# A change to a kernel

A Trainium2 kernel in raw Bass. Each change is traced through the code before it is run; then its result is given, and at the end why.

## The inputs

From the reference program:

~~~python
kernel_name = 'mk_seq_postln_d1_jaxref_r2_a62a91'
~~~

The reference program's inputs, by name, type and shape:

~~~text
L0_attn_x: float32 [4, 2048, 512]
L0_attn_fwd_log_real: float32 [128]
L0_attn_fwd_imag: float32 [128]
L0_attn_fwd_B_real: float32 [128, 512]
L0_attn_fwd_B_imag: float32 [128, 512]
L0_attn_fwd_C_real: float32 [512, 128]
L0_attn_fwd_C_imag: float32 [512, 128]
L0_attn_fwd_D: float32 [512]
L0_attn_fwd_log_Delta: float32 [128]
L0_attn_bwd_log_real: float32 [128]
L0_attn_bwd_imag: float32 [128]
L0_attn_bwd_B_real: float32 [128, 512]
L0_attn_bwd_B_imag: float32 [128, 512]
L0_attn_bwd_C_real: float32 [512, 128]
L0_attn_bwd_C_imag: float32 [512, 128]
L0_attn_bwd_D: float32 [512]
L0_attn_bwd_log_Delta: float32 [128]
L0_ffn_weight: float32 [512, 512]
~~~

## The kernel

This version passes the check below. Parts that the changes do not touch are left out, as marked.

~~~python
import concourse.bass as bass
from concourse import mybir
from collections import namedtuple
from contextlib import ExitStack
import numpy as np
P = 128
NB, L, H = 4, 2048, 512
T = 512
NK = L // T
HB = H // P
TB = T // P
EPS = 1e-5
LAM_MIN = 1e-6
MAGIC = 12582912.0
TWO_PI = 2 * np.pi
PI_1 = float(np.float32(6.28125))
PI_2 = float(np.float32(TWO_PI - PI_1))
PI_3 = float(np.float32(TWO_PI - PI_1 - PI_2))
PI_DOWN = float(np.nextafter(np.float32(np.pi), np.float32(0)))
F_, B_ = 0, 1
ORDER = (0, 3, 1, 2)
SCANS = (((0, 0), (1, 3), (0, 1), (0, 2)),
         ((1, 1), (0, 3), (1, 0), (0, 2)))
TAIL = ((NB - 1, 1, B_), (NB - 1, 3, F_), (NB - 1, 0, B_))
Half = namedtuple("Half", "visit scan")
def plan():
    halves = []
    for b in range(NB):
        for i in range(NK):
            for d in (F_, B_):
                back, c = SCANS[d][i]
                halves.append(Half((b, ORDER[i], d), (b - back, c, d) if b >= back else None))
    return halves + [Half(None, s) for s in TAIL]
HALVES = plan()
NV = 2 * NB * NK
SCANNED = [h.scan for h in HALVES if h.scan]
NUMBER = {s: n for n, s in enumerate(SCANNED)}
AT = {s: q for q, s in enumerate(h.scan for h in HALVES) if s}
def live(q):
    return HALVES[q].visit is not None and HALVES[q].visit == HALVES[q].scan
def opens(s):
    b, c, d = s
    return NUMBER[s] < NUMBER[(b, c, 1 - d)]
def chunks_by_end():
    out, at = [], 0
    for s in SCANNED:
        if not opens(s):
            at = max(at + 2, AT[s] + 3)
            out.append((s[0], s[1], at))
    return out
FEEDS = chunks_by_end()
PAIRS = {}
# ... lines 53 to 55 left out
END = max(PAIRS)
FEED_OF = {(b_, c_): f_ for f_, (b_, c_, _) in enumerate(FEEDS)}
def slots(spans, n):
    out, held = {}, [-1] * n
    before = {}
    who = [None] * n
    for key, begin, end in spans:
        i = min((k for k in range(n) if held[k] < begin), key=lambda k: held[k])
        out[key], before[key] = i, who[i]
        held[i], who[i] = end, key
    return out, before
V_SLOT, V_BEFORE = slots([(HALVES[q].visit, q, AT[HALVES[q].visit]) for q in range(NV) if not live(q)], 4)
NG = 5
G_SLOT, G_BEFORE = slots([((s[0], s[1]), AT[s] + 1, FEEDS[FEED_OF[(s[0], s[1])]][2])
                          for s in SCANNED if opens(s)], NG)
SECONDS = [s for s in SCANNED if not opens(s)]
SECOND = {s: k for k, s in enumerate(SECONDS)}
FIRST_B = min(n for n, s in enumerate(SCANNED) if s[2] == B_)
SECOND_OF = {s[0:2]: s for s in SECONDS}
W = 2 * P
LEAD = min(PAIRS)
TAIL_AT = NV - 1
ALONE = len(HALVES) + 1
Y_AT = {n: AT[s] + 1 for n, s in enumerate(SCANNED)}
Y_AT[0], Y_AT[2] = 3, 6
Y_OF = {q: n for n, q in Y_AT.items()}
def feed_set(q):
    if q <= TAIL_AT:
        return 2
    if q < ALONE:
        return 0 if (q - TAIL_AT) % 2 else 2
    return (1, 0, 2)[(q - ALONE) % 3]
STEP_OF = {p: q for q, p in PAIRS.items()}
SET_BEFORE = {}
for p_ in sorted(STEP_OF):
    SET_BEFORE[p_] = max((o for o in range(p_) if feed_set(STEP_OF[o]) == feed_set(STEP_OF[p_])), default=None)
def feed_bank(pf, pu, pair, k):
    i = feed_set(STEP_OF[pair])
    return pf[:, k, :] if i == 2 else pu[:, i, k, :]
def scan_banks(q):
    if q > TAIL_AT:
        return 1
    d = HALVES[q].scan[2]
    return 1 - d if beside(q) else d
def beside(q):
    return LEAD <= q <= TAIL_AT and not live(q)
def build(nc, x_d, bt_d, ct_d, wt_d, d_d, par_d, out_d):
    f32, f32r = mybir.dt.float32, mybir.dt.float32r
    ALU = mybir.AluOpType
    ACT = mybir.ActivationFunctionType
    ctx = ExitStack()
    with ctx:
        def sb(name, shape, dt=f32):
            return ctx.enter_context(nc.sbuf_tensor(name, [P] + shape, dt))
        def sem(name):
            return ctx.enter_context(nc.semaphore(name))
        x_a = sb("x_a", [HB, T])
        x_b = sb("x_b", [2, HB, T])
        x_hi = sb("x_hi", [HB, T], f32r)
        x_lo = sb("x_lo", [HB, T], f32r)
        bt_hi = sb("bt_hi", [HB, 4, P], f32r)
        bt_lo = sb("bt_lo", [HB, 4, P], f32r)
        ct_hi = sb("ct_hi", [4, H], f32r)
        ct_lo = sb("ct_lo", [4, H], f32r)
# ... lines 120 to 150 left out
        pu = ctx.enter_context(nc.psum_tensor("pu", [P, 2, 2, T], f32))
        py = ctx.enter_context(nc.psum_tensor("py", [P, 2, T], f32))
        pf = ctx.enter_context(nc.psum_tensor("pf", [P, 2, T], f32))
# ... lines 154 to 170 left out
        u_done = sem("u_done")
        in_products, rotated = sem("in_products"), sem("rotated")
        scanned, out_products = sem("scanned"), sem("out_products")
        st_ready, carried = sem("st_ready"), sem("carried")
        st_hi_ready, st_lo_ready = sem("st_hi_ready"), sem("st_lo_ready")
        seeded, y_done, gelu_ready, added = sem("seeded"), sem("y_done"), sem("gelu_ready"), sem("added")
# ... lines 177 to 184 left out
        phase = g[:, 0, :, :].rearrange("p (d c) t -> p d c t", d=2)
        bt_raw = g[:, 1, :, :].rearrange("p h (c q) -> p h c q", c=4)
        ct_raw = g[:, 2, :, :]
        wt_raw = g[:, 3, :, :]
# ... lines 189 to 193 left out
        log_re_delta, lambda_im = par[:, 0:4], par[:, 4:6]
        exps = sb("exps", [4])
        minus_re, delta = exps[:, 0:2], exps[:, 2:4]
        e_const = sb("e_const", [4])
        pairs = sb("pairs", [13, 2])
        (exponent, theta, turns, th_lo, lam_re, lam_im, is_small, keep, modulus, temp, lr, li,
         first_cos) = (pairs[:, i, :] for i in range(13))
        first_phase = sb("first_phase", [2, 2])
        first_sin = sb("first_sin", [2])
        gain = sb("gain", [3, 2])
        abs_sum, half_scale = sb("abs_sum", [1]), sb("half_scale", [1])
        minus_half_scale = sb("minus_half_scale", [1])
        def scan_of(q):
            return HALVES[q].scan if 0 <= q < len(HALVES) else None
        x_hi_2, x_lo_2 = (t[:, :, :, :].rearrange("p s h w -> p (s h w)").rearrange("p (h t) -> p h t", h=HB)
                          for t in (s_hi, s_lo))
        SECOND_HOME = (2, 4)
        def x_raw(i):
            return x_b[:, i, :, :] if i < 2 else x_a[:, :, :]
        def x_split(i):
            return (x_hi_2, x_lo_2) if i in SECOND_HOME else (x_hi[:, :, :], x_lo[:, :, :])
        def visit_before(i):
            return max((k for k in range(1, i) if (k in SECOND_HOME) == (i in SECOND_HOME)), default=None)
        def part(i, e):
            return 2 * (i - 1) + e + 1
        def splits(q):
            if q < LEAD:
                return {0: 2, 2: 3, 6: 4, 8: 5}.get(q)
            return (q + 1) // 2 if q % 2 and q + 1 < NV and (q + 1) // 2 > (LEAD - 1) // 2 + 1 else None
        block = ctx.enter_context(nc.Block())
        @block.sync
        def _(sp):
            def load_for_visit(i):
                b, k = divmod(i, NK)
                for e in range(2):
                    if i > 2:
                        sp.wait_ge(x_lo_ready, part(i - 1, e))
                    h = slice(2 * e, 2 * e + 2)
                    sp.dma_start(x_raw(i)[:, h, :], x_d[NK * b + ORDER[k], :, h, :])\
                      .then_inc(x_first[i][e] if i < 2 else xa_loaded[e], 16)
            def load_for_scan(n):
                b, c, _ = SCANNED[n]
                if n == 2:
                    sp.wait_ge(u_done, 2)
                if n == 3:
                    sp.wait_ge(x_lo_ready, part(1, 1))
                if n >= 2:
                    sp.wait_ge(seeded, HB * (n - 1))
                    if opens(SCANNED[n - 2]):
                        sp.wait_ge(added, 2 * (n - 1))
                sp.dma_start(x_b[:, n % 2, :, :], x_d[NK * b + c]).then_inc(xb_loaded[n % 2], 16)
            def store(pair):
                f, half = divmod(pair, 2)
                b, c, _ = FEEDS[f]
                for k in range(2):
                    t = 2 * half + k
                    if pair == PAIRS[END] and k == 1:
                        sp.wait_ge(last_ready, 1)
                    else:
                        sp.wait_ge(final_ready, 2 * pair + k + 1)
                    sp.dma_start(out_d[NK * b + c, P * t:P * t + P, :], res[:, t, :]).then_inc(stored[t], 16)
            sp.dma_start(par[:, :], par_d).then_inc(par_loaded, 16)
            sp.dma_start(bt_raw[:, :, 0:2, :], bt_d[:, :, 0:2, :]).then_inc(bt_loaded[F_], 16)
            load_for_visit(0)
            sp.dma_start(bt_raw[:, :, 2:4, :], bt_d[:, :, 2:4, :]).then_inc(bt_loaded[B_], 16)
            sp.dma_start(ct_raw, ct_d).then_inc(out_weights_loaded, 16)
            sp.dma_start(d_sb[:, :, :], d_d).then_inc(out_weights_loaded, 16)
            load_for_visit(1)
            sp.dma_start(wt_raw, wt_d).then_inc(wt_loaded, 16)
            load_for_visit(2)
            for q in range(END + 1):
                if scan_of(q) and q <= TAIL_AT and NUMBER[scan_of(q)] >= 2:
                    load_for_scan(NUMBER[scan_of(q)])
                if scan_of(q + 1) and q >= TAIL_AT:
                    load_for_scan(NUMBER[scan_of(q + 1)])
                if splits(q) and splits(q) + 1 < NB * NK:
                    load_for_visit(splits(q) + 1)
                if q in PAIRS:
                    store(PAIRS[q])
            for t in range(TB):
                sp.wait_ge(stored[t], 16 * len(FEEDS))
        @block.tensor
        def _(pe):
            def u_products(q, blocks):
                i, d = divmod(q, 2)
                hi, lo = x_split(i)
                if blocks[0] == 0:
                    if q >= 2:
                        pe.wait_ge(rotated, q - 1)
                        if scan_of(q - 2) and not beside(q - 2):
                            pe.wait_ge(st_ready, NUMBER[scan_of(q - 2)] + 1)
                        if beside(q - 1):
                            pe.wait_ge(st_ready, NUMBER[scan_of(q - 1)] + 1)
                    if i == 1:
                        pe.wait_ge(bt_hi_ready, d + 1)
                for h in blocks:
                    e = h // 2
                    if i == 0:
                        if h == 0:
                            pe.wait_ge(bt_loaded[d], 16)
                        if d == F_ and h % 2 == 0:
                            pe.wait_ge(x_first[0][e], 16)
                        for c in range(2):
                            mm = nc.tensor.matmul(pu[:, d, c, :], bt_raw[:, h, 2 * d + c, :], x_raw(0)[:, h, :],
                                                  start=(h == 0), stop=(h == HB - 1))
                        continue
                    if d == F_ and h % 2 == 0:
                        pe.wait_ge(x_hi_ready, part(i, e))
                    for c in range(2):
                        nc.tensor.matmul(pu[:, d, c, :], bt_hi[:, h, 2 * d + c, :], hi[:, h, :],
                                         start=(h == 0), stop=False)
                    if i == 1 and h == 0:
                        pe.wait_ge(bt_lo_ready, d + 1)
                    for c in range(2):
                        nc.tensor.matmul(pu[:, d, c, :], bt_lo[:, h, 2 * d + c, :], hi[:, h, :],
                                         start=False, stop=False)
                    if d == F_ and h % 2 == 0:
                        pe.wait_ge(x_lo_ready, part(i, e))
                    for c in range(2):
                        mm = nc.tensor.matmul(pu[:, d, c, :], bt_hi[:, h, 2 * d + c, :], lo[:, h, :],
                                              start=False, stop=(h == HB - 1))
                    if d == B_ and h == 1:
                        mm.then_inc(x_used, 1)
                if blocks[-1] == HB - 1:
                    mm.then_inc(u_done, 1)
            def y_products(n, e):
                d = SCANNED[n][2]
                if n == 0 and e == 0:
                    pe.wait_ge(ct_hi_ready, 1)
                    pe.wait_ge(ct_lo_ready, 1)
                if n == FIRST_B and e == 0:
                    pe.wait_ge(ct_hi_ready, 2)
                    pe.wait_ge(ct_lo_ready, 2)
                pe.wait_ge(st_hi_ready, n + 1)
                for k in range(2):
                    h = 2 * e + k
                    pe.wait_ge(seeded, HB * n + h + 1)
                    for c in range(2):
                        nc.tensor.matmul(py[:, k, :], ct_hi[:, 2 * d + c, P * h:P * h + P], st_hi[:, c, :],
                                         start=False, stop=False, skip_group_check=True)
                        nc.tensor.matmul(py[:, k, :], ct_lo[:, 2 * d + c, P * h:P * h + P], st_hi[:, c, :],
                                         start=False, stop=False, skip_group_check=True)
                pe.wait_ge(st_lo_ready, n + 1)
                for k in range(2):
                    h = 2 * e + k
                    for c in range(2):
                        mm = nc.tensor.matmul(py[:, k, :], ct_hi[:, 2 * d + c, P * h:P * h + P], st_lo[:, c, :],
                                              start=False, stop=(c == 1), skip_group_check=True)
                mm.then_inc(y_done, 1)
            def transposes(pair):
                pe.wait_ge(r_ready, pair + 1)
                if pair == 0:
                    pe.wait_ge(ident_ready, 2)
                    pe.wait_ge(wc_ready, HB)
                before = SET_BEFORE[pair]
                if before is not None:
                    pe.wait_ge(final_ready, 2 * before + 2)
                elif feed_set(STEP_OF[pair]) < 2:
                    last = max(q for q in range(STEP_OF[pair]) if scan_of(q)
                               and scan_banks(q) == feed_set(STEP_OF[pair]))
                    pe.wait_ge(st_ready, NUMBER[scan_of(last)] + 1)
                for k in range(2):
                    bank = feed_bank(pf, pu, pair, k)
                    for h in range(HB):
                        mm = nc.tensor.matmul(bank[:, P * h:P * h + P], r[:, h, P * k:P * k + P], ident[:, :],
                                              start=(h == 0), stop=False, is_transpose=True, skip_group_check=True)
                    mm.then_inc(t_done, 1)
            def feed_forward(pair, k):
                bank = feed_bank(pf, pu, pair, k)
                if k == 0:
                    pe.wait_ge(s_hi_ready, pair + 1)
                if pair > PAIRS[TAIL_AT]:
                    pe.wait_ge(r_stats, 2 * (pair - PAIRS[TAIL_AT]) - 1 + k)
                else:
                    pe.wait_ge(summed_up, 2 * pair + k + 1)
                for h in range(HB):
                    nc.tensor.matmul(bank, s_hi[:, pair % 2, h, P * k:P * k + P], wc[:, h, :],
                                     start=False, stop=False, skip_group_check=True)
                if k == 0:
                    pe.wait_ge(s_lo_ready, pair + 1)
                for h in range(HB):
                    mm = nc.tensor.matmul(bank, s_lo[:, pair % 2, h, P * k:P * k + P], wc[:, h, :],
                                          start=False, stop=(h == HB - 1), skip_group_check=True)
                mm.then_inc(ff_done, 1)
            def warm_up():
                pe.wait_ge(over_h_ready, 1)
                for _ in range(20):
                    nc.tensor.matmul(pf[:, 1, 0:P], over_h[:, :], over_h[:, :], start=True, stop=True)
            def prime():
                pe.wait_ge(bt_hi_ready, 1)
                for k in range(2):
                    nc.tensor.matmul(py[:, k, :], bt_hi[:, 0, 0, :], bt_hi[:, 0:2, 0:2, :], start=True, stop=True)\
                      .then_inc(primed, 1)
            def mean_setup():
                pe.wait_ge(abs_sums, 1)
                pe.wait_ge(over_h_ready, 1)
                nc.tensor.matmul(pf[:, 0, 0:1], over_h[:, :], abs_sum[:, :], start=True, stop=True)\
                  .then_inc(mean_abs, 1)
            def row_means_setup():
                pe.wait_ge(ternary_ready, 1)
                for h in range(HB):
                    mm = nc.tensor.matmul(pf[:, 1, :], over_h[:, :], ternary[:, h, :],
                                          start=(h == 0), stop=(h == HB - 1))
                mm.then_inc(row_means, 1)
            first, second, whole = range(0, 2), range(2, HB), range(HB)
            warm_up()
            u_products(0, whole)
            for q in range(LEAD):
                n = Y_OF.get(q)
                if n is None:
                    u_products(q + 1, whole)
                else:
                    u_products(q + 1, first)
                    y_products(n, 0)
                    u_products(q + 1, second)
                    y_products(n, 1)
                if q == 0:
                    prime()
                if q == 1:
                    mean_setup()
                if q == 6:
                    row_means_setup()
            for q in range(LEAD, TAIL_AT):
                transposes(PAIRS[q])
                y_products(Y_OF[q], 0)
                feed_forward(PAIRS[q], 0)
                feed_forward(PAIRS[q], 1)
                y_products(Y_OF[q], 1)
                u_products(q + 1, whole)
            transposes(PAIRS[TAIL_AT])
            for q in range(TAIL_AT, ALONE):
                y_products(Y_OF[q], 0)
                feed_forward(PAIRS[q], 0)
# ... lines 427 to 435 left out
        def _(act):
            def weights_high(d):
                act.wait_ge(bt_loaded[d], 16)
                c = slice(2 * d, 2 * d + 2)
                nc.scalar.activation(bt_hi[:, :, c, :], bt_raw[:, :, c, :], ACT.Copy).then_inc(bt_hi_ready, 1)
            def first_turn():
                act.wait_ge(theta_ready, 1)
                nc.scalar.activation(first_sin[:, :], first_phase[:, 0, :], ACT.Sin)
                nc.scalar.activation(first_cos, first_phase[:, 1, :], ACT.Sin, scale=-1.0).then_inc(first_sincos, 1)
            def tables(d):
                act.wait_ge(phase_ready, d + 1)
                nc.scalar.activation(tab[:, d, 1, :], phase[:, d, 0, :], ACT.Sin)
                nc.scalar.activation(tab[:, d, 0, :], phase[:, d, 1, :], ACT.Sin, scale=-1.0).then_inc(sincos_ready, 1)
            def out_weights_parts(d):
                act.wait_ge(out_weights_loaded, 32)
                act.wait_ge(gain_ready, 1)
                part = ct_part[d]
                for i, (c, f) in enumerate(((0, 0), (0, 1), (1, 1), (1, 2))):
                    op = nc.scalar.activation(part[:, i, :], ct_raw[:, 2 * d + c, :], ACT.Identity,
                                              scale=gain[:, f, d:d + 1])
                op.then_inc(ct_scaled, 1)
            def out_weights_high(d):
                act.wait_ge(ct_turned, d + 1)
                c = slice(2 * d, 2 * d + 2)
                nc.scalar.activation(ct_hi[:, c, :], ct_raw[:, c, :], ACT.Copy).then_inc(ct_hi_ready, 1)
            def abs_setup():
                act.wait_ge(wt_loaded, 16)
                act.wait_ge(sincos_ready, 2)
                nc.scalar.activation(g[:, 0, :, :], wt_raw, ACT.Abs, accum_out=abs_sum[:, :]).then_inc(abs_sums, 1)
            def x_high(i, e):
                if i < 2:
                    act.wait_ge(x_first[i][e], 16)
                else:
                    act.wait_ge(xa_loaded[e], 16 * (i - 1))
                last = visit_before(i)
                if last is not None and e == 0:
                    act.wait_ge(x_used, last)
                elif last is not None:
                    act.wait_ge(u_done, 2 * last + 2)
                h = slice(2 * e, 2 * e + 2)
                nc.scalar.activation(x_split(i)[0][:, h, :], x_raw(i)[:, h, :], ACT.Copy).then_inc(x_hi_ready, 1)
            def states_high(n):
                if n:
                    act.wait_ge(y_done, 2 * n)
                act.wait_ge(st_ready, n + 1)
                nc.scalar.activation(st_hi[:, :, :], st[:, :, :], ACT.Copy).then_inc(st_hi_ready, 1)
                b, _, d = SCANNED[n]
                edge = T - 1 if d == F_ else 0
                nc.scalar.activation(carry[:, d, b % 2, :], st[:, :, edge], ACT.Copy).then_inc(carried, 1)
            def seeds(n, e):
                d = SCANNED[n][2]
                if n < 2:
                    act.wait_ge(x_first[n][0], 16)
                    act.wait_ge(x_first[n][1], 16)
                else:
                    act.wait_ge(xb_loaded[n % 2], 16 * (n // 2))
                if n == 0 and e == 0:
                    act.wait_ge(primed, 2)
                    act.wait_ge(out_weights_loaded, 32)
                else:
                    act.wait_ge(gelu_ready, 2 * n + e)
                for k in range(2):
                    h = 2 * e + k
                    nc.scalar.activation(py[:, k, :], x_b[:, n % 2, h, :], ACT.Identity,
                                         scale=d_sb[:, d, h:h + 1]).then_inc(seeded, 1)
            def gelu(n, e):
                s = SCANNED[n]
                key = s[0:2]
                if opens(s):
                    before = G_BEFORE[key]
                    if e == 0 and before is not None:
                        act.wait_ge(s_lo_ready, 2 * FEED_OF[before] + 2)
                        act.wait_ge(r_ready, 2 * FEED_OF[before] + 2)
                    elif e == 0 and G_SLOT[key] >= 3:
                        act.wait_ge(ternary_ready, 1)
                    dst = g[:, G_SLOT[key], 2 * e:2 * e + 2, :]
                else:
                    if SECOND[s]:
                        act.wait_ge(added, 2 * NUMBER[SECONDS[SECOND[s] - 1]] + e + 1)
                    dst = g2[:, e, :, :]
                act.wait_ge(y_done, 2 * n + e + 1)
                nc.scalar.activation(dst, py[:, :, :], ACT.Gelu).then_inc(gelu_ready, 1)
            def summed(pair):
                f, e = divmod(pair, 2)
                key = FEEDS[f][0:2]
                act.wait_ge(added, 2 * NUMBER[SECOND_OF[key]] + 2)
                return g[:, G_SLOT[key], :, W * e:W * e + W]
            def scaled(pair):
                if pair == 0:
                    act.wait_ge(scale_ready, 1)
                else:
                    act.wait_ge(t_done, 2 * pair)
                nc.scalar.activation(r[:, :, :], summed(pair), ACT.Identity, scale=inv_scale[:, 0:1]).then_inc(r_ready, 1)
            def high(pair):
                if pair >= 2:
                    act.wait_ge(ff_done, 2 * (pair - 1))
                else:
                    act.wait_ge(u_done, 2 * SECOND_HOME[-1] + 2)
                nc.scalar.activation(s_hi[:, pair % 2, :, :], summed(pair), ACT.Copy).then_inc(s_hi_ready, 1)
            def sums(pair):
# ... lines 536 to 539 left out
                for k in range(2):
                    tile = 2 * pair + k
                    act.wait_ge(t_done, tile + 1)
                    nc.scalar.activation(square[:, k, :], feed_bank(pf, pu, pair, k), ACT.Square,
                                         accum_out=square_sum[:, k:k + 1]).then_inc(squared, 1)
                    nc.scalar.activation(copied[:, k, :], feed_bank(pf, pu, pair, k), ACT.Copy,
                                         accum_out=plain_sum[:, pair % 2, k:k + 1]).then_inc(summed_up, 1)
                act.wait_ge(squared, 2 * pair + 2)
# ... lines 548 to 550 left out
            def final(pair):
                act.wait_ge(shift_ready, pair + 1)
                for k in range(1 if pair == PAIRS[END] else 2):
                    tile = 2 * pair + k
                    if tile >= TB:
                        act.wait_ge(stored[tile % TB], 16 * (tile // TB))
                    nc.scalar.activation(res[:, tile % TB, :], feed_bank(pf, pu, pair, k), ACT.Identity,
                                         bias=shift[:, k:k + 1], scale=rstd[:, k:k + 1]).then_inc(final_ready, 1)
            first_turn()
            weights_high(F_)
            weights_high(B_)
            tables(F_)
            tables(B_)
            x_high(1, 0)
            x_high(1, 1)
            out_weights_parts(F_)
            out_weights_parts(B_)
            abs_setup()
            out_weights_high(F_)
            for q in range(LEAD):
                n = Y_OF.get(q)
                if n is not None:
                    gelu(n, 0)
                    seeds(n, 1)
                if splits(q):
                    x_high(splits(q), 0)
                    x_high(splits(q), 1)
                if scan_of(q):
                    states_high(NUMBER[scan_of(q)])
                if n is not None:
                    gelu(n, 1)
                if q == 0:
                    seeds(0, 0)
                elif q + 1 in Y_OF and Y_OF[q + 1]:
                    seeds(Y_OF[q + 1], 0)
                if q == 1:
                    out_weights_high(B_)
            scaled(PAIRS[LEAD])
            high(PAIRS[LEAD])
            for q in range(LEAD, TAIL_AT + 1):
                n = Y_OF[q]
                if splits(q):
                    x_high(splits(q), 0)
                sums(PAIRS[q])
                gelu(n, 0)
                seeds(n, 1)
                if splits(q):
                    x_high(splits(q), 1)
                scaled(PAIRS[q + 1])
                high(PAIRS[q + 1])
                states_high(n + 1)
                gelu(n, 1)
                seeds(n + 1, 0)
                final(PAIRS[q])
            for q in range(TAIL_AT + 1, ALONE):
# ... lines 606 to 612 left out
                gelu(n, 1)
                if scan_of(q):
                    seeds(n + 1, 0)
                    states_high(n + 1)
            scaled(PAIRS[ALONE + 1])
            for q in range(ALONE, END + 1):
# ... lines 619 to 625 left out
        def _(pool):
            count = [0]
            def link(ins):
                count[0] += 1
                ins.then_inc(pool_step, 1)
                pool.wait_ge(pool_step, count[0])
# ... lines 632 to 636 left out
            def tt(out, a, b_, op):
                link(nc.gpsimd.tensor_tensor(out, a, b_, op))
            def ts(out, a, s1, s2, op1, op2=None):
                link(nc.gpsimd.tensor_scalar(out, a, s1, s2, op1, op2) if op2 else
                     nc.gpsimd.tensor_scalar(out, a, s1, s2, op1))
            def constants_setup():
                nc.gpsimd.memset(ident[:, :], 0.0).then_inc(ident_ready, 1)
                pool.wait_ge(ident_ready, 1)
                nc.gpsimd.affine_select(out=ident[:, :], in_=ident[:, :], compare_op=ALU.not_equal, fill=1.0,
                                        base=0, pattern=[[-1, P]], channel_multiplier=1).then_inc(ident_ready, 1)
# ... lines 647 to 660 left out
            def decay_setup():
                pool.wait_ge(exponent_ready, 1)
                nc.gpsimd.tensor_tensor(rho[:, :], e_const[:, 0:2], exponent, ALU.pow).then_inc(decay_ready, 1)
# ... lines 664 to 680 left out
            def weights_low(d):
                pool.wait_ge(bt_hi_ready, d + 1)
                c = slice(2 * d, 2 * d + 2)
                nc.gpsimd.tensor_tensor(bt_lo[:, :, c, :], bt_raw[:, :, c, :], bt_hi[:, :, c, :].bitcast(f32),
                                        ALU.subtract).then_inc(bt_lo_ready, 1)
            def out_weights_low(d):
                pool.wait_ge(ct_hi_ready, d + 1)
                c = slice(2 * d, 2 * d + 2)
                nc.gpsimd.tensor_tensor(ct_lo[:, c, :], ct_raw[:, c, :], ct_hi[:, c, :].bitcast(f32),
                                        ALU.subtract).then_inc(ct_lo_ready, 1)
            def x_low(i, e):
                pool.wait_ge(x_hi_ready, part(i, e))
                h = slice(2 * e, 2 * e + 2)
                hi, lo = x_split(i)
                nc.gpsimd.tensor_tensor(lo[:, h, :], x_raw(i)[:, h, :], hi[:, h, :].bitcast(f32),
                                        ALU.subtract).then_inc(x_lo_ready, 1)
            def out_weights_turn(d):
                pool.wait_ge(ct_scaled, d + 1)
                nc.gpsimd.tensor_tensor(ct_raw[:, 2 * d:2 * d + 2, :], ct_part[d][:, 0:2, :], ct_part[d][:, 2:4, :],
                                        ALU.add).then_inc(ct_turned, 1)
            def states_low(n):
                pool.wait_ge(st_hi_ready, n + 1)
                nc.gpsimd.tensor_tensor(st_lo[:, :, :], st[:, :, :], st_hi[:, :, :].bitcast(f32),
                                        ALU.subtract).then_inc(st_lo_ready, 1)
            def norm_factors(pair):
                pool.wait_ge(var_ready, pair + 1)
                if pair:
                    pool.wait_ge(final_ready, 2 * pair)
                nc.gpsimd.tensor_tensor(rstd[:, :], var[:, :], minus_half[:, :], ALU.pow).then_inc(rstd_ready, 1)
                pool.wait_ge(rstd_ready, pair + 1)
                nc.gpsimd.tensor_tensor(shift[:, :], neg_mean[:, :], rstd[:, :], ALU.mult).then_inc(shift_ready, 1)
            def sum_low(pair):
                f, e = divmod(pair, 2)
                pool.wait_ge(s_hi_ready, pair + 1)
                nc.gpsimd.tensor_tensor(s_lo[:, pair % 2, :, :], g[:, G_SLOT[FEEDS[f][0:2]], :, W * e:W * e + W],
                                        s_hi[:, pair % 2, :, :].bitcast(f32), ALU.subtract).then_inc(s_lo_ready, 1)
            def add(n, e):
                s = SCANNED[n]
                h = slice(2 * e, 2 * e + 2)
                total = g[:, G_SLOT[s[0:2]], h, :]
                pool.wait_ge(gelu_ready, 2 * n + e + 1)
                if opens(s):
                    other = x_b[:, n % 2, h, :]
                else:
                    pool.wait_ge(added, 2 * NUMBER[(s[0], s[1], 1 - s[2])] + e + 1)
                    other = g2[:, e, :, :]
                nc.gpsimd.tensor_tensor(total, total, other, ALU.add).then_inc(added, 1)
            decay_setup()
            modulus_setup()
            gain_setup()
            pool.wait_ge(phase_ready, 2)
            weights_low(F_)
            weights_low(B_)
            x_low(1, 0)
            x_low(1, 1)
            out_weights_turn(F_)
            constants_setup()
            out_weights_turn(B_)
            for q in range(LEAD):
                n = Y_OF.get(q)
                if n is not None:
                    add(n, 0)
                if splits(q):
                    x_low(splits(q), 0)
                    x_low(splits(q), 1)
                if scan_of(q):
                    states_low(NUMBER[scan_of(q)])
                if n is not None:
                    add(n, 1)
                if q == 0:
                    out_weights_low(F_)
                if q == 1:
                    out_weights_low(B_)
            sum_low(PAIRS[LEAD])
            for q in range(LEAD, ALONE):
                n = Y_OF[q]
                if splits(q):
                    x_low(splits(q), 0)
                add(n, 0)
                if splits(q):
                    x_low(splits(q), 1)
                sum_low(PAIRS[q + 1])
                if q <= TAIL_AT:
                    norm_factors(PAIRS[q])
                if scan_of(q):
                    states_low(n + 1)
                if q > TAIL_AT:
                    norm_factors(PAIRS[q])
# ... lines 769 to 774 left out
        def _(dve):
            count = [0]
            def link(ins):
                count[0] += 1
                ins.then_inc(setup_step, 1)
                dve.wait_ge(setup_step, count[0])
            V = nc.vector
            def tables_setup():
# ... lines 783 to 803 left out
                link(V.tensor_tensor(th_lo, theta, th_hi[:, :].bitcast(f32), ALU.subtract))
                for d in (F_, B_):
                    ph, q = phase[:, d, 0, :], phase[:, d, 1, :]
                    link(V.tensor_scalar(ph, jv[:, d, :], th_hi[:, d:d + 1].bitcast(f32), None, ALU.mult))
# ... lines 808 to 811 left out
                    link(V.scalar_tensor_tensor(out=ph, in0=jv[:, d, :], scalar=th_lo[:, d:d + 1], in1=ph,
                                                op0=ALU.mult, op1=ALU.add))
                    link(V.tensor_scalar(ph, ph, PI_DOWN, -PI_DOWN, ALU.min, ALU.max))
                    link(V.scalar_tensor_tensor(out=q, in0=ph, scalar=-1.0, in1=ph, op0=ALU.mult, op1=ALU.max))
                    V.tensor_scalar(q, q, float(np.pi / 2), None, ALU.subtract).then_inc(phase_ready, 1)
                    if d == F_:
                        dve.wait_ge(modulus_ready, 1)
                        V.reciprocal(modulus, modulus).then_inc(inverse_ready, 1)
            def thresholds_setup():
                dve.wait_ge(mean_abs, 1)
                link(V.tensor_scalar(scale[:, :], pf[:, 0, 0:1], 1.0 / H, EPS, ALU.mult, ALU.max))
                link(V.tensor_scalar(half_scale[:, :], scale[:, :], 0.5, None, ALU.mult))
                link(V.tensor_scalar(minus_half_scale[:, :], scale[:, :], -0.5, None, ALU.mult))
                link(V.reciprocal(inv_scale[:, :], scale[:, :]))
                V.tensor_scalar(eps_2[:, :], inv_scale[:, :], inv_scale[:, 0:1], EPS * EPS, ALU.mult, ALU.mult)\
                 .then_inc(scale_ready, 1)
            def ternary_setup():
                link(V.tensor_scalar(below, wt_raw, minus_half_scale[:, :], None, ALU.is_lt))
                V.scalar_tensor_tensor(out=ternary, in0=wt_raw, scalar=half_scale[:, 0:1], in1=below,
                                       op0=ALU.is_gt, op1=ALU.subtract).then_inc(ternary_ready, 1)
            def centre_setup():
                dve.wait_ge(row_means, 1)
                for h in range(HB):
                    V.tensor_tensor(wc[:, h, :], ternary[:, h, :], pf[:, 1, :], ALU.subtract).then_inc(wc_ready, 1)
            def wide(d, c):
                return tab[:, d, c:c + 1, :].to_broadcast([P, 2, T])
            def rotate_in(q):
                visit = HALVES[q].visit
                d = visit[2]
                u = pu[:, d, :, :]
                if q < 2:
                    dve.wait_ge(sincos_ready, q + 1)
                if q:
                    dve.wait_ge(rotated, q)
                    o = q if beside(q) else q - 1
                    if scan_of(o):
                        dve.wait_ge(st_ready, NUMBER[scan_of(o)] + 1)
                dve.wait_ge(u_done, q + 1)
                V.tensor_tensor(prod[:, :, :], u, wide(d, 0), ALU.mult)
                V.tensor_tensor(u, u, wide(d, 1), ALU.mult).then_inc(in_products, 1)
                dve.wait_ge(in_products, q + 1)
                if live(q):
                    re, im = u[:, 1, :], u[:, 0, :]
                else:
                    re, im = (v[:, V_SLOT[visit], c, :] for c in range(2))
                V.tensor_tensor(re, prod[:, 0, :], u[:, 1, :], ALU.add)
                V.tensor_tensor(im, prod[:, 1, :], u[:, 0, :], ALU.subtract).then_inc(rotated, 1)
            def scan(q):
                b, c, d = s = HALVES[q].scan
                dve.wait_ge(rotated, q if beside(q) else min(q + 1, NV))
                if NUMBER[s]:
                    dve.wait_ge(st_ready, NUMBER[s])
                begins = c == (0 if d == F_ else NK - 1)
                if not begins:
                    before = (b, c - 1, F_) if d == F_ else (b, c + 1, B_)
                    dve.wait_ge(carried, NUMBER[before] + 1)
                if q == 0:
                    dve.wait_ge(decay_ready, 1)
                for k in range(2):
                    z = pu[:, scan_banks(q), 1 - k, :]
                    xs = z if live(q) else v[:, V_SLOT[s], k, :]
                    if d == B_:
                        z, xs = z[:, ::-1], xs[:, ::-1]
                    init = 0.0 if begins else carry[:, d, b % 2, k:k + 1]
                    op = V.tensor_tensor_scan(z, rho[:, d:d + 1].to_broadcast([P, T]), xs, init, ALU.mult, ALU.add)
                op.then_inc(scanned, 1)
            def turn_out(q):
                n = NUMBER[HALVES[q].scan]
                d = HALVES[q].scan[2]
                u = pu[:, scan_banks(q), :, :]
                dve.wait_ge(scanned, n + 1)
                V.tensor_tensor(prod[:, :, :], u, wide(d, 0), ALU.mult)
                V.tensor_tensor(u, u, wide(d, 1), ALU.mult).then_inc(out_products, 1)
            def states_out(q):
                n = NUMBER[HALVES[q].scan]
                u = pu[:, scan_banks(q), :, :]
                dve.wait_ge(out_products, n + 1)
                if n:
                    dve.wait_ge(st_lo_ready, n)
                    dve.wait_ge(carried, n)
                V.tensor_tensor(st[:, 0, :], prod[:, 1, :], u[:, 0, :], ALU.subtract)
                V.tensor_tensor(st[:, 1, :], prod[:, 0, :], u[:, 1, :], ALU.add).then_inc(st_ready, 1)
            def rotate_out(q):
                turn_out(q)
                states_out(q)
            def result_stats(pair):
                for k in range(2):
                    tile = 2 * pair + k
                    dve.wait_ge(ff_done, tile + 1)
                    V.bn_stats(stats[:, k, :], feed_bank(pf, pu, pair, k)).then_inc(w_stats, 1)
                for k in range(2):
                    dve.wait_ge(w_stats, 2 * pair + k + 1)
# ... lines 904 to 916 left out
            def sum_stats(pair):
                late = pair - PAIRS[TAIL_AT] - 1
                for k in range(2):
                    dve.wait_ge(t_done, 2 * pair + k + 1)
                    V.bn_stats(stats_r[:, k, :], feed_bank(pf, pu, pair, k)).then_inc(r_stats, 1)
                for k in range(2):
                    dve.wait_ge(r_stats, 2 * late + k + 1)
                    op = V.bn_aggr(mv_r[:, k, :], stats_r[:, k, :])
                op.then_inc(r_moments, 1)
                dve.wait_ge(r_moments, late + 1)
                V.tensor_scalar(r_var[:, pair % 2, :], mv_r[:, :, 1], EPS, eps_2[:, 0:1], ALU.mult, ALU.add)\
                 .then_inc(r_term, 1)
            def tile_stats(pair, k):
                dve.wait_ge(ff_done, 2 * pair + k + 1)
                V.bn_stats(stats[:, k, :], feed_bank(pf, pu, pair, k)).then_inc(w_stats, 1)
            def variance(pair):
                for k in range(2):
                    dve.wait_ge(w_stats, 2 * pair + k + 1)
                    op = V.bn_aggr(mv[:, k, :], stats[:, k, :])
                op.then_inc(w_moments, 1)
                dve.wait_ge(w_moments, pair + 1)
                dve.wait_ge(r_term, pair - PAIRS[TAIL_AT])
                dve.wait_ge(shift_ready, pair)
                V.tensor_scalar(neg_mean[:, :], mv[:, :, 0], -1.0, None, ALU.mult)
                V.tensor_scalar(var[:, 0:1], mv[:, 0, 1:2], r_var[:, pair % 2, 0:1], None, ALU.add)
                V.tensor_scalar(var[:, 1:2], mv[:, 1, 1:2], r_var[:, pair % 2, 1:2], None, ALU.add)\
                 .then_inc(var_ready, 1)
            def final(pair, k):
                tile = 2 * pair + k
                dve.wait_ge(shift_ready, pair + 1)
                dve.wait_ge(stored[tile % TB], 16 * (tile // TB))
                V.tensor_scalar(res[:, tile % TB, :], feed_bank(pf, pu, pair, k), rstd[:, k:k + 1], shift[:, k:k + 1],
                                ALU.mult, ALU.add).then_inc(last_ready, 1)
            tables_setup()
            for q in range(LEAD):
                rotate_in(q)
                if scan_of(q):
                    scan(q)
                    rotate_out(q)
                if q == 2:
                    thresholds_setup()
                if q == 5:
                    ternary_setup()
                if q == 8:
                    centre_setup()
            for q in range(LEAD, TAIL_AT + 1):
                if live(q):
                    rotate_in(q)
                    scan(q)
                    rotate_out(q)
                else:
                    scan(q)
                    rotate_out(q)
                    rotate_in(q)
                result_stats(PAIRS[q])
            for q in range(TAIL_AT + 1, ALONE):
                sum_stats(PAIRS[q])
                if scan_of(q):
                    scan(q)
                    turn_out(q)
                tile_stats(PAIRS[q], 0)
                if scan_of(q):
                    states_out(q)
                tile_stats(PAIRS[q], 1)
# ... lines 981 to 989 left out
def kernel(**inputs):
# ... lines 991 to 1007 left out
    args = [nc.dram_tensor(f"{n}_dram", v.shape, _mybir.dt.from_np(v.dtype), kind="ExternalInput").ap()
            for n, v in arrays.items()]
    out = nc.dram_tensor("out_dram", (NB * NK, T, H), _mybir.dt.float32, kind="ExternalOutput").ap()
# ... lines 1011 to 1014 left out
~~~

## The check

Each version is built for the chip and then run in the instruction-level simulator with its race detector on. The run must end, and the outputs must be finite and agree with the reference within bounds. A version can fail by a data race, a semaphore race, a deadlock, NaN or inf, wrong values, a read of memory that it has not written, or a refusal by the build. The simulator fills memory that was never written with NaN and refuses most reads of bytes that still belong to an earlier tile.

## Change 1, to the kernel above

~~~diff
--- before.py
+++ after.py
@@ -77,7 +77,7 @@
 TAIL_AT = NV - 1
 ALONE = len(HALVES) + 1
 Y_AT = {n: AT[s] + 1 for n, s in enumerate(SCANNED)}
-Y_AT[0], Y_AT[2] = 3, 6
+Y_AT[0], Y_AT[1], Y_AT[2] = 4, 5, 6
 Y_OF = {q: n for n, q in Y_AT.items()}
 def feed_set(q):
     if q <= TAIL_AT:
@@ -95,8 +95,14 @@
 def scan_banks(q):
     if q > TAIL_AT:
         return 1
+    if live(q):
+        return in_banks(q)
     d = HALVES[q].scan[2]
     return 1 - d if beside(q) else d
+def in_banks(q):
+    return {2: 2, 3: 0, 4: 1, 5: 2}.get(q, q % 2)
+def in_banks_before(q):
+    return max((o for o in range(q) if in_banks(o) == in_banks(q)), default=None)
 def beside(q):
     return LEAD <= q <= TAIL_AT and not live(q)
 def build(nc, x_d, bt_d, ct_d, wt_d, d_d, par_d, out_d):
@@ -203,6 +209,8 @@
         gain = sb("gain", [3, 2])
         abs_sum, half_scale = sb("abs_sum", [1]), sb("half_scale", [1])
         minus_half_scale = sb("minus_half_scale", [1])
+        def banks(i):
+            return pf[:, :, :] if i == 2 else pu[:, i, :, :]
         def scan_of(q):
             return HALVES[q].scan if 0 <= q < len(HALVES) else None
         x_hi_2, x_lo_2 = (t[:, :, :, :].rearrange("p s h w -> p (s h w)").rearrange("p (h t) -> p h t", h=HB)
@@ -218,7 +226,7 @@
             return 2 * (i - 1) + e + 1
         def splits(q):
             if q < LEAD:
-                return {0: 2, 2: 3, 6: 4, 8: 5}.get(q)
+                return {2: 3, 6: 4, 8: 5}.get(q)
             return (q + 1) // 2 if q % 2 and q + 1 < NV and (q + 1) // 2 > (LEAD - 1) // 2 + 1 else None
         block = ctx.enter_context(nc.Block())
         @block.sync
@@ -261,6 +269,7 @@
             load_for_visit(1)
             sp.dma_start(wt_raw, wt_d).then_inc(wt_loaded, 16)
             load_for_visit(2)
+            load_for_visit(3)
             for q in range(END + 1):
                 if scan_of(q) and q <= TAIL_AT and NUMBER[scan_of(q)] >= 2:
                     load_for_scan(NUMBER[scan_of(q)])
@@ -277,11 +286,13 @@
             def u_products(q, blocks):
                 i, d = divmod(q, 2)
                 hi, lo = x_split(i)
+                out = banks(in_banks(q))
                 if blocks[0] == 0:
-                    if q >= 2:
-                        pe.wait_ge(rotated, q - 1)
-                        if scan_of(q - 2) and not beside(q - 2):
-                            pe.wait_ge(st_ready, NUMBER[scan_of(q - 2)] + 1)
+                    o = in_banks_before(q)
+                    if o is not None:
+                        pe.wait_ge(rotated, o + 1)
+                        if scan_of(o) and not beside(o):
+                            pe.wait_ge(st_ready, NUMBER[scan_of(o)] + 1)
                         if beside(q - 1):
                             pe.wait_ge(st_ready, NUMBER[scan_of(q - 1)] + 1)
                     if i == 1:
@@ -294,23 +305,23 @@
                         if d == F_ and h % 2 == 0:
                             pe.wait_ge(x_first[0][e], 16)
                         for c in range(2):
-                            mm = nc.tensor.matmul(pu[:, d, c, :], bt_raw[:, h, 2 * d + c, :], x_raw(0)[:, h, :],
+                            mm = nc.tensor.matmul(out[:, c, :], bt_raw[:, h, 2 * d + c, :], x_raw(0)[:, h, :],
                                                   start=(h == 0), stop=(h == HB - 1))
                         continue
                     if d == F_ and h % 2 == 0:
                         pe.wait_ge(x_hi_ready, part(i, e))
                     for c in range(2):
-                        nc.tensor.matmul(pu[:, d, c, :], bt_hi[:, h, 2 * d + c, :], hi[:, h, :],
+                        nc.tensor.matmul(out[:, c, :], bt_hi[:, h, 2 * d + c, :], hi[:, h, :],
                                          start=(h == 0), stop=False)
                     if i == 1 and h == 0:
                         pe.wait_ge(bt_lo_ready, d + 1)
                     for c in range(2):
-                        nc.tensor.matmul(pu[:, d, c, :], bt_lo[:, h, 2 * d + c, :], hi[:, h, :],
+                        nc.tensor.matmul(out[:, c, :], bt_lo[:, h, 2 * d + c, :], hi[:, h, :],
                                          start=False, stop=False)
                     if d == F_ and h % 2 == 0:
                         pe.wait_ge(x_lo_ready, part(i, e))
                     for c in range(2):
-                        mm = nc.tensor.matmul(pu[:, d, c, :], bt_hi[:, h, 2 * d + c, :], lo[:, h, :],
+                        mm = nc.tensor.matmul(out[:, c, :], bt_hi[:, h, 2 * d + c, :], lo[:, h, :],
                                               start=False, stop=(h == HB - 1))
                     if d == B_ and h == 1:
                         mm.then_inc(x_used, 1)
@@ -387,6 +398,7 @@
             def mean_setup():
                 pe.wait_ge(abs_sums, 1)
                 pe.wait_ge(over_h_ready, 1)
+                pe.wait_ge(rotated, 6)
                 nc.tensor.matmul(pf[:, 0, 0:1], over_h[:, :], abs_sum[:, :], start=True, stop=True)\
                   .then_inc(mean_abs, 1)
             def row_means_setup():
@@ -409,9 +421,9 @@
                     y_products(n, 1)
                 if q == 0:
                     prime()
-                if q == 1:
+                if q == 5:
                     mean_setup()
-                if q == 6:
+                if q == 7:
                     row_means_setup()
             for q in range(LEAD, TAIL_AT):
                 transposes(PAIRS[q])
@@ -564,9 +576,10 @@
             x_high(1, 0)
             x_high(1, 1)
             out_weights_parts(F_)
+            x_high(2, 0)
+            x_high(2, 1)
             out_weights_parts(B_)
             abs_setup()
-            out_weights_high(F_)
             for q in range(LEAD):
                 n = Y_OF.get(q)
                 if n is not None:
@@ -581,9 +594,10 @@
                     gelu(n, 1)
                 if q == 0:
                     seeds(0, 0)
+                    out_weights_high(F_)
                 elif q + 1 in Y_OF and Y_OF[q + 1]:
                     seeds(Y_OF[q + 1], 0)
-                if q == 1:
+                if q == 2:
                     out_weights_high(B_)
             scaled(PAIRS[LEAD])
             high(PAIRS[LEAD])
@@ -733,9 +747,9 @@
             weights_low(B_)
             x_low(1, 0)
             x_low(1, 1)
+            x_low(2, 0)
+            x_low(2, 1)
             out_weights_turn(F_)
-            constants_setup()
-            out_weights_turn(B_)
             for q in range(LEAD):
                 n = Y_OF.get(q)
                 if n is not None:
@@ -749,8 +763,10 @@
                     add(n, 1)
                 if q == 0:
                     out_weights_low(F_)
-                if q == 1:
+                    out_weights_turn(B_)
+                if q == 2:
                     out_weights_low(B_)
+                    constants_setup()
             sum_low(PAIRS[LEAD])
             for q in range(LEAD, ALONE):
                 n = Y_OF[q]
@@ -838,7 +854,7 @@
             def rotate_in(q):
                 visit = HALVES[q].visit
                 d = visit[2]
-                u = pu[:, d, :, :]
+                u = banks(in_banks(q))
                 if q < 2:
                     dve.wait_ge(sincos_ready, q + 1)
                 if q:
@@ -868,7 +884,7 @@
                 if q == 0:
                     dve.wait_ge(decay_ready, 1)
                 for k in range(2):
-                    z = pu[:, scan_banks(q), 1 - k, :]
+                    z = banks(scan_banks(q))[:, 1 - k, :]
                     xs = z if live(q) else v[:, V_SLOT[s], k, :]
                     if d == B_:
                         z, xs = z[:, ::-1], xs[:, ::-1]
@@ -878,13 +894,13 @@
             def turn_out(q):
                 n = NUMBER[HALVES[q].scan]
                 d = HALVES[q].scan[2]
-                u = pu[:, scan_banks(q), :, :]
+                u = banks(scan_banks(q))
                 dve.wait_ge(scanned, n + 1)
                 V.tensor_tensor(prod[:, :, :], u, wide(d, 0), ALU.mult)
                 V.tensor_tensor(u, u, wide(d, 1), ALU.mult).then_inc(out_products, 1)
             def states_out(q):
                 n = NUMBER[HALVES[q].scan]
-                u = pu[:, scan_banks(q), :, :]
+                u = banks(scan_banks(q))
                 dve.wait_ge(out_products, n + 1)
                 if n:
                     dve.wait_ge(st_lo_ready, n)
@@ -953,9 +969,8 @@
                 if scan_of(q):
                     scan(q)
                     rotate_out(q)
-                if q == 2:
+                if q == 6:
                     thresholds_setup()
-                if q == 5:
                     ternary_setup()
                 if q == 8:
                     centre_setup()
~~~

### Trace

Step 1. The diff, in order.
- `Y_AT`: n0 moves from 3 to 4, n1 is pinned at 5, n2 stays at 6. This feeds `Y_OF` on PE, ACT and Pool.
- `scan_banks`, `in_banks`, `in_banks_before`, `banks(i)`: visits 2 to 5 use sets 2 (`pf`), 0, 1, 2.
- `splits` loses `0: 2`; `load_for_visit(3)` moves ahead of the SP loop.
- `u_products`: new output set, and waits on `rotated` and `st_ready` taken from the previous user of the set.
- `mean_setup` gains `rotated` >= 6 and moves to q=5; `row_means_setup` moves to q=7.
- ACT: `x_high(2, ·)` is hoisted; `out_weights_high(F_)` moves to q=0 and `(B_)` to q=2.
- Pool: `x_low(2, ·)` is hoisted; `out_weights_turn(B_)` goes to q=0; `constants_setup` and `out_weights_low(B_)` go to q=2.
- DVE: `rotate_in`, `scan`, `turn_out`, `states_out` use `banks`; thresholds and ternary move to q=6.

Step 2. The plan by hand. From `SCANS`, b=0: q0 scans (0,0,F) live; q1 none; q2 none, since `(1, 3)` needs b>=1; q3 scans (0,3,B) live; q4 (0,1,F) live; q5 none; q6 (0,2,F) live; q7 (0,2,B) live. b=1: q8 (1,0,F) live; q9 (0,1,B), not live. So n0..n6 sit at q = 0, 3, 4, 6, 7, 8, 9. The first feed is at `max(2, 7 + 3)` = 10. The PAIRS lines are left out, but `splits` and this value fit LEAD = 10.

Step 3. `Y_OF` is now {4:0, 5:1, 6:2, 7:3, 8:4, 9:5, ...}. Key 3 is absent, whereas before it held n0.

Step 4. Banks. `in_banks` for q0..q10 is 0,1,2,0,1,2,0,1,0,1,0, and the previous users are None,None,None,0,1,2,3,4,6,7,8. Can u_products(3) overwrite set 0 while q0 is being turned out? It waits `rotated` >= 1 and `st_ready` >= 1, and `states_out(0)` posts the latter after its last read. u_products(4) on set 1 waits `rotated` >= 2; q1 has no scan. u_products(5) on `pf` waits `rotated` >= 3, posted after rotate_in(2) has read `pf` into `prod` and `v`. u_products(6) waits `rotated` >= 4 and `st_ready` >= 2. These are closed by `pe.wait_ge(rotated, o + 1)` and the `st_ready` line.

Step 5. Does `scan_banks` agree with the visit? Live q3 gives 0, q4 gives 1, q6 0, q7 1. q9 is neither live nor beside, so it uses its d = 1, the same set as rotate_in(9), which precedes it on DVE. u_products(11) waits `st_ready` >= 7 for it. No mismatch.

Step 6. `pf` has other users. `warm_up` precedes u_products(2) on the same PE queue, and the Trainium skill's page "TensorE: Matmul & The Clock Gate" says matmuls start and complete in program order. `mean_setup` writes `pf[:, 0, 0:1]` after `rotated` >= 6, so q5's read is over. `row_means_setup` comes after that on PE. Both are ordered.

Step 7. Hoisted x work. `x_high(2,e)` waits `xa_loaded[e]` >= 16; `visit_before(2)` is None, and its target is `s_hi`, first used there by visit 2. SP's `load_for_visit(3)` waits `x_lo_ready` >= part(2,0)=3 and part(2,1)=4, which the hoisted x_low(2) posts. No cycle arises here.

Step 8. Weights. `out_weights_high(F_)` waits `ct_turned` >= 1, from Pool's turn before its loop. `out_weights_turn(B_)` on Pool at q=0 waits `ct_scaled` >= 2, posted before the ACT loop. At q=2 ACT waits `ct_turned` >= 2, already posted on that path. n1 is the first B scan and its y_products needs `ct_hi_ready` 2, at PE q=5. That is consistent. `constants_setup` raises only `ident_ready`; where `over_h_ready` is raised is in left-out lines and is not guessed at.

Step 9. The question left by step 3 is whether the later `Y_AT[0]` suits ACT's order. The ACT loop:
- q=0: no n; `states_high(0)` has no y wait; `seeds(0, 0)` raises `seeded` to 2; `out_weights_high(F_)`.
- q=1: nothing.
- q=2: `x_high(3, ·)` and `out_weights_high(B_)`. x_high(3) needs `xa_loaded` 32 and, as visit_before(3)=1, `x_used` >= 1 and `u_done` >= 4. u_products(3) runs at PE q=2 once its set is free, so this clears.
- q=3: `Y_OF.get(3)` is None, so neither `gelu(0, 0)` nor `seeds(0, 1)` is issued. `scan_of(3)` is n1, so `states_high(1)` comes next: `if n: act.wait_ge(y_done, 2 * n)`, that is `y_done` >= 2.

Step 10. Who raises `y_done` to 2? Only `mm.then_inc(y_done, 1)` in `y_products`, so y_products(0,0) and y_products(0,1) must both finish. PE reaches them at q=4: u_products(5, first), y_products(0,0), u_products(5, second), y_products(0,1). The first needs `seeded` 1 and 2, `st_hi_ready` 1 and `st_lo_ready` 1, all present, so `y_done` becomes 1.

y_products(0,1) executes `pe.wait_ge(seeded, HB * n + h + 1)` with h=2, which is `seeded` >= 3. `seeded` stands at 2.

Step 11. Who posts the third seed? `seeds(0, 1)`, which ACT issues in its q=4 trip after `gelu(0, 0)`. ACT is still in the q=3 trip, waiting for `y_done` >= 2. The `elif` at q=3 does not help: `Y_OF[4]` is 0 and so falsy, and it stands after states_high in any case. ACT waits for PE and PE waits for ACT. Under the old plan the q=3 trip issued gelu(0,0) and seeds(0,1) before states_high(1), and that order is gone.

Step 12. Can other engines break the cycle? Pool at q=3 waits in `states_low(1)` for `st_hi_ready` >= 2, which ACT owes. DVE at q=4 stops in `states_out` on `st_lo_ready` >= 2. SP has no seed increments. Nobody else touches `seeded` or `y_done`.

Step 13. Weighing. The bank rotation through `pf` is ordered everywhere traced, and no race or unwritten read was found before q=3. The cycle between `y_done` >= 2 on ACT and `seeded` >= 3 on PE depends on program order alone, so it holds on every schedule. The forecast is a hang: ACT in `states_high(1)`, PE in `y_products(0, 1)`.

Verdict before the run: it deadlocks (chance of passing: 2 in 100).

### Result

The version deadlocked.

~~~text
DeadlockException: Deadlock detected!
simulate(): machine quiescent with 41 timeline(s) still parked — deadlock:
  core 0 I-3268: parked on SemWait { wait: SyncWait { sync_type: semaphore, id: 152, ant_name: Some("y_done"), wait_mode: sem_ge_imm, wait_value: Some(2), wait_reg: None }, receive_overhead_ns: 4 }
  core 0 I-4577: parked on SemWait { wait: SyncWait { sync_type: semaphore, id: 149, ant_name: Some("st_hi_ready"), wait_mode: sem_ge_imm, wait_value: Some(2), wait_reg: None }, receive_overhead_ns: 35 }
  core 0 I-504: parked on SemWait { wait: SyncWait { sync_type: semaphore, id: 151, ant_name: Some("seeded"), wait_mode: sem_ge_imm, wait_value: Some(3), wait_reg: None }, receive_overhead_ns: 29 }
[cut]
~~~

## Trying a fix

Steps 9 to 12 found it: `y_done` 2 is ACT's wait, `seeded` 3 PE's, `st_hi_ready` 2 Pool's; the rest is cut. The `Y_AT` line is the fault, for n1 too: `states_high(2)` at q=4 precedes `seeds(1, 1)` at 5. Both need their old halves, 3 and 4.

~~~diff
--- before.py
+++ after.py
@@ -78,5 +78,5 @@
 ALONE = len(HALVES) + 1
 Y_AT = {n: AT[s] + 1 for n, s in enumerate(SCANNED)}
-Y_AT[0], Y_AT[1], Y_AT[2] = 4, 5, 6
+Y_AT[0], Y_AT[2] = 3, 6
 Y_OF = {q: n for n, q in Y_AT.items()}
 def feed_set(q):
~~~

ACT now issues `gelu(0, 0)` and `seeds(0, 1)` before `states_high(1)` at q=3, and the n1 pair before `states_high(2)` at q=4, so PE can reach `y_done` 2 and 4. PE needs the B weights at q=4; ACT and Pool make them at q=2. The bank rotation and hoists stay. The main risk is a hidden fault around `ct_part`, `ternary` or `constants_setup`, whose placement or contents are partly left out; the printed waits otherwise close. Chance of passing: 82 in 100.

The patched version passed the check.

The pass bears out that the two changed `Y_AT` entries made the hang. That n1 had to move back as well follows from the code and was not tested on its own. The patched version was not run on a chip. The patch cures the cycle and leaves every wait in place. It gives up the later halves of n0 and n1, and keeps the rotation through `pf` and the hoists. Another place to mend, not tried here, is the placement of `states_high` in ACT's loop, with `states_low` on Pool.

## Why change 1 failed

The deciding rule comes from the code: waits in one engine's stream are met in program order, so an instruction that a wait depends on cannot stand behind that wait on the same engine. Before the change, each `gelu(n, 0)` and `seeds(n, 1)` stood no later than the trip of `states_high(n + 1)`, and ahead of it there.

A chip would hang too (not run). The Trainium skill's "Debugging Trainium Hangs" names unsatisfiable semaphore waits as a cause.

The trace in hindsight. Steps 9 to 11 decided it.

Step 12 is false in "Nobody else touches `seeded` or `y_done`". SP waits on `seeded` in `load_for_scan`; what holds is that nobody else increments either semaphore.

The trace did not follow the next trip, where `states_high(2)` at q=4 would ask for `y_done` >= 4 too early. Step 8 left `over_h_ready` to unprinted lines; the parked waits shown do not name it, and the patched version passes with `constants_setup` in the same place.

To carry over. When a table that places one stage of a software pipeline is shifted, check every other stage in the same engine's loop still placed by the old index: a wait for the stage's completion must not come ahead of the instructions on that engine that feed it.
